# Per-engine interleaving of expert work with attention: Vector and Sync run some expert tasks later than the other engines

A Trainium2 kernel in raw Bass, reviewed for correctness before it was run.

## The reference

~~~python
import numpy as np
import jax
import jax.numpy as jnp
def _softmax(x, axis=-1):
    return jax.nn.softmax(x, axis=axis)
def _gelu(x):
    return jax.nn.gelu(x, approximate=True)
def _silu(x):
    return jax.nn.silu(x)
def _sigmoid(x):
    return jax.nn.sigmoid(x)
def _layernorm(x, axis=-1, eps=1e-05):
    m = jnp.mean(x, axis=axis, keepdims=True)
    v = jnp.var(x, axis=axis, keepdims=True)
    return (x - m) / jnp.sqrt(v + eps)
def _scatter_add(tgt, idx, src, axis=0):
    return tgt.at[idx].add(src)
def _segment_sum(src, seg, n):
    return jax.ops.segment_sum(src, seg, n)
kernel_name = 'mk_seq_preln_d1_jaxref_r4_3eaa76'
def setup_inputs(seed: int=0):
    np.random.seed(seed)
    _w = jnp.asarray
    def _L0_attn_setup():
        import jax, jax.numpy as jnp
        import numpy as np
        D = 256
        H = 8
        NUM_LEVELS = 3
        CHUNK0 = 128
        OVERLAP = 64
        def _mha(x, Win, bin_, Wout, bout):
            B, T, _ = x.shape
            dh = D // H
            qkv = x @ Win.T + bin_
            q, k, v = jnp.split(qkv, 3, axis=-1)
            q = q.reshape(B, T, H, dh)
            k = k.reshape(B, T, H, dh)
            v = v.reshape(B, T, H, dh)
            scale = 1.0 / jnp.sqrt(jnp.asarray(dh, x.dtype))
            scores = jnp.einsum('bqhd,bkhd->bhqk', q, k) * scale
            attn = jax.nn.softmax(scores, axis=-1)
            out = jnp.einsum('bhqk,bkhd->bqhd', attn, v).reshape(B, T, D)
            return out @ Wout.T + bout
        def _forward(x, params):
            B, L, _ = x.shape
            chunk = min(CHUNK0, L)
            cur = x
            for level in range(NUM_LEVELS):
                stride = chunk - OVERLAP
                outs = [_mha(cur[:, i:min(i + chunk, L)], *params[level]) for i in range(0, L, stride)]
                cur = jnp.concatenate(outs, axis=1)[:, :L]
                chunk *= 2
            return cur
        key = jax.random.key(seed)
        ks = jax.random.split(key, 1 + 4 * NUM_LEVELS)
        inp = {'x': jax.random.normal(ks[0], (4, 2048, D), dtype=jnp.float32)}
        for l in range(NUM_LEVELS):
            k0, k1, k2, k3 = ks[1 + 4 * l:5 + 4 * l]
            inp[f'Win{l}'] = jax.random.normal(k0, (3 * D, D), dtype=jnp.float32) * 0.02
            inp[f'bin{l}'] = jax.random.normal(k1, (3 * D,), dtype=jnp.float32) * 0.02
            inp[f'Wout{l}'] = jax.random.normal(k2, (D, D), dtype=jnp.float32) * 0.02
            inp[f'bout{l}'] = jax.random.normal(k3, (D,), dtype=jnp.float32) * 0.02
        return inp
    _L0_attn_in = _L0_attn_setup()
    def _L0_ffn_setup():
        import jax, jax.numpy as jnp
        import numpy as np
        E = 8
        K = 2
        key = jax.random.key(seed)
        ks = jax.random.split(key, 8)
        B, T, d = (4, 512, 256)
        h = 4 * d // E
        s = 0.02
        X = jax.random.normal(ks[0], (B, T, d), jnp.float32)
        routing_W = jax.random.normal(ks[1], (E, d), jnp.float32) * s
        expert_bias = jnp.zeros((E,), jnp.float32)
        sW1 = jax.random.normal(ks[2], (d, h), jnp.float32) * s
        sb1 = jnp.zeros((h,), jnp.float32)
        sW2 = jax.random.normal(ks[3], (h, d), jnp.float32) * s
        sb2 = jnp.zeros((d,), jnp.float32)
        rW1 = jax.random.normal(ks[4], (E, d, h), jnp.float32) * s
        rb1 = jnp.zeros((E, h), jnp.float32)
        rW2 = jax.random.normal(ks[5], (E, h, d), jnp.float32) * s
        rb2 = jnp.zeros((E, d), jnp.float32)
        return dict(X=X, routing_W=routing_W, expert_bias=expert_bias, sW1=sW1, sb1=sb1, sW2=sW2, sb2=sb2, rW1=rW1, rb1=rb1, rW2=rW2, rb2=rb2)
    _L0_ffn_in = _L0_ffn_setup()
    _d = {'L0_attn_x': _L0_attn_in['x'], 'L0_attn_Win0': _L0_attn_in['Win0'], 'L0_attn_bin0': _L0_attn_in['bin0'], 'L0_attn_Wout0': _L0_attn_in['Wout0'], 'L0_attn_bout0': _L0_attn_in['bout0'], 'L0_attn_Win1': _L0_attn_in['Win1'], 'L0_attn_bin1': _L0_attn_in['bin1'], 'L0_attn_Wout1': _L0_attn_in['Wout1'], 'L0_attn_bout1': _L0_attn_in['bout1'], 'L0_attn_Win2': _L0_attn_in['Win2'], 'L0_attn_bin2': _L0_attn_in['bin2'], 'L0_attn_Wout2': _L0_attn_in['Wout2'], 'L0_attn_bout2': _L0_attn_in['bout2'], 'L0_ffn_routing_W': _L0_ffn_in['routing_W'], 'L0_ffn_expert_bias': _L0_ffn_in['expert_bias'], 'L0_ffn_sW1': _L0_ffn_in['sW1'], 'L0_ffn_sb1': _L0_ffn_in['sb1'], 'L0_ffn_sW2': _L0_ffn_in['sW2'], 'L0_ffn_sb2': _L0_ffn_in['sb2'], 'L0_ffn_rW1': _L0_ffn_in['rW1'], 'L0_ffn_rb1': _L0_ffn_in['rb1'], 'L0_ffn_rW2': _L0_ffn_in['rW2'], 'L0_ffn_rb2': _L0_ffn_in['rb2']}
    _x0 = _d['L0_attn_x']
    _d['L0_attn_x'] = jax.random.normal(jax.random.fold_in(jax.random.key(seed), 1), (8, 1024, 256), dtype=_x0.dtype)
    del _x0
    return _d
def reference(L0_attn_x, L0_attn_Win0, L0_attn_bin0, L0_attn_Wout0, L0_attn_bout0, L0_attn_Win1, L0_attn_bin1, L0_attn_Wout1, L0_attn_bout1, L0_attn_Win2, L0_attn_bin2, L0_attn_Wout2, L0_attn_bout2, L0_ffn_routing_W, L0_ffn_expert_bias, L0_ffn_sW1, L0_ffn_sb1, L0_ffn_sW2, L0_ffn_sb2, L0_ffn_rW1, L0_ffn_rb1, L0_ffn_rW2, L0_ffn_rb2):
    def _L0_attn_ref(x, Win0, bin0, Wout0, bout0, Win1, bin1, Wout1, bout1, Win2, bin2, Wout2, bout2):
        import jax, jax.numpy as jnp
        import numpy as np
        D = 256
        H = 8
        NUM_LEVELS = 3
        CHUNK0 = 128
        OVERLAP = 64
        def _mha(x, Win, bin_, Wout, bout):
            B, T, _ = x.shape
            dh = D // H
            qkv = x @ Win.T + bin_
            q, k, v = jnp.split(qkv, 3, axis=-1)
            q = q.reshape(B, T, H, dh)
            k = k.reshape(B, T, H, dh)
            v = v.reshape(B, T, H, dh)
            scale = 1.0 / jnp.sqrt(jnp.asarray(dh, x.dtype))
            scores = jnp.einsum('bqhd,bkhd->bhqk', q, k) * scale
            attn = jax.nn.softmax(scores, axis=-1)
            out = jnp.einsum('bhqk,bkhd->bqhd', attn, v).reshape(B, T, D)
            return out @ Wout.T + bout
        def _forward(x, params):
            B, L, _ = x.shape
            chunk = min(CHUNK0, L)
            cur = x
            for level in range(NUM_LEVELS):
                stride = chunk - OVERLAP
                outs = [_mha(cur[:, i:min(i + chunk, L)], *params[level]) for i in range(0, L, stride)]
                cur = jnp.concatenate(outs, axis=1)[:, :L]
                chunk *= 2
            return cur
        params = [(Win0, bin0, Wout0, bout0), (Win1, bin1, Wout1, bout1), (Win2, bin2, Wout2, bout2)]
        return _forward(x, params)
    def _L0_ffn_ref(X, routing_W, expert_bias, sW1, sb1, sW2, sb2, rW1, rb1, rW2, rb2):
        import jax, jax.numpy as jnp
        import numpy as np
        E = 8
        K = 2
        B, T, d = X.shape
        shared = jax.nn.silu(X @ sW1 + sb1) @ sW2 + sb2
        logits = jnp.einsum('btd,ed->bte', X, routing_W) + expert_bias
        activation = jnp.sqrt(jax.nn.softplus(logits))
        top_vals, top_idx = jax.lax.top_k(activation, K)
        combine = jnp.sum(jax.nn.one_hot(top_idx, E, dtype=X.dtype) * top_vals[..., None], axis=-2)
        Xf = X.reshape(-1, d)
        cf = combine.reshape(-1, E)
        hdn = jax.nn.silu(jnp.einsum('nd,edh->enh', Xf, rW1) + rb1[:, None, :])
        y = jnp.einsum('enh,ehd->end', hdn, rW2) + rb2[:, None, :]
        routed = jnp.einsum('ne,end->nd', cf, y).reshape(B, T, d)
        return shared + routed
    x = L0_attn_x
    x = x + _L0_attn_ref(_layernorm(x, axis=-1), L0_attn_Win0, L0_attn_bin0, L0_attn_Wout0, L0_attn_bout0, L0_attn_Win1, L0_attn_bin1, L0_attn_Wout1, L0_attn_bout1, L0_attn_Win2, L0_attn_bin2, L0_attn_Wout2, L0_attn_bout2)
    x = x + _L0_ffn_ref(_layernorm(x, axis=-1), L0_ffn_routing_W, L0_ffn_expert_bias, L0_ffn_sW1, L0_ffn_sb1, L0_ffn_sW2, L0_ffn_sb2, L0_ffn_rW1, L0_ffn_rb1, L0_ffn_rW2, L0_ffn_rb2)
    return x
_drawn_inputs = setup_inputs
def setup_inputs(seed=0):
    import zlib
    import numpy as np
    out = dict(_drawn_inputs(seed))
    spreads = {'L0_ffn_expert_bias': (0.0, 0.8),
     'L0_ffn_sb1': (0.0, 2.0),
     'L0_ffn_sb2': (0.0, 2.0),
     'L0_ffn_rb1': (0.0, 2.0),
     'L0_ffn_rb2': (0.0, 2.0)}
    factors = {'L0_attn_Win0': 8.0,
     'L0_attn_bin0': 8.0,
     'L0_attn_Wout0': 8.0,
     'L0_attn_bout0': 8.0,
     'L0_attn_Win1': 8.0,
     'L0_attn_bin1': 8.0,
     'L0_attn_Wout1': 8.0,
     'L0_attn_bout1': 8.0,
     'L0_attn_Win2': 8.0,
     'L0_attn_bin2': 4.592,
     'L0_attn_Wout2': 5.248,
     'L0_attn_bout2': 64.0,
     'L0_ffn_routing_W': 8.0,
     'L0_ffn_sW1': 24.86,
     'L0_ffn_sW2': 8.0,
     'L0_ffn_rW1': 8.0,
     'L0_ffn_rW2': 8.0}
    for name, (base, spread) in spreads.items():
        noise = np.random.default_rng([zlib.crc32(name.encode()), seed]).standard_normal(out[name].shape)
        drawn = base * np.exp(spread * noise) if base else spread * noise
        out[name] = jnp.asarray(drawn.astype(out[name].dtype))
    for name, factor in factors.items():
        out[name] = (out[name] * factor).astype(out[name].dtype)
    return out
~~~

## The kernel before

This version passed the check below.

Parts that the change does not touch are left out, as marked.

~~~python
from contextlib import ExitStack
import concourse.bass as bass
from concourse import mybir
from concourse.alu_op_type import AluOpType as ALU
F32 = mybir.dt.float32
F32R = mybir.dt.float32r
U32 = mybir.dt.uint32
ACT = mybir.ActivationFunctionType
AX_X = mybir.AxisListType.X
P = 128
BANK = 512
LN_EPS = 1e-5
OVERLAP = 64
SENTINEL = -3.0e38
EXP_TANH = "exp_and_others"
W_STEP, W_NORM, W_SMAX, W_DENSE, W_STACK, W_LEVEL = (1, 1, 1.5), 2, (0.3, 1, 1.5), 0.4, 8, 4
LOG1P_TERMS = (13, 11, 9, 7, 5, 3)
class Level:
    def __init__(self, width, out_len):
        self.width = width
        self.stride = width - OVERLAP
        self.windows = -(-out_len // width)
        self.out_len = out_len
        self.tokens = (self.windows - 1) * self.stride + width
        self.ktiles = width // P
        self.heads_per_item = BANK // width
        self.items = 4 // self.heads_per_item
        self.per_unit = BANK // width
        self.units = [list(range(u, min(u + self.per_unit, self.windows)))
                      for u in range(0, self.windows, self.per_unit)]
        self.vtiles = self.windows * self.ktiles
    def queries(self, w):
        return min(self.width, self.out_len - w * self.width)
    def unit_len(self, u):
        return sum(self.queries(w) for w in self.units[u])
    def steps(self, u):
        return [(w, kt) for w in self.units[u] for kt in range(self.ktiles)]
    def key_chunks(self):
        return [(c, min(BANK, self.tokens - c)) for c in range(0, self.tokens, BANK)]
def make_levels(seq, width0, n):
    widths = [width0 << i for i in range(n)]
    out_len, levels = seq, []
    for w in reversed(widths):
        lev = Level(w, out_len)
        levels.append(lev)
        out_len = lev.tokens
    return levels[::-1]
def attention_plan(levels, out_tiles):
    plan = [("T1", kt) for kt in range(2)] + [("HOOK", 1)]
    for l, lev in enumerate(levels):
        for hg in range(2):
            for c in range(len(lev.key_chunks())):
                plan += [("K", l, hg, c), ("HOOK", W_DENSE)]
        for u in range(2):
            for hg in range(2):
                plan += [("Q", l, hg, u), ("HOOK", W_DENSE)]
        for v in range(0, lev.vtiles, 2):
            plan += [("V", l, v), ("HOOK", W_DENSE)]
        plan.append(("HOOK", W_STACK))
        if l == len(levels) - 1:
            plan.append(("L1",))
# ... lines 62 to 93 left out
    for t in range(0, out_tiles, 2):
        plan.append(("OP", t))
    return plan
def expert_plan(groups, pairs):
    plan = [("F1", 0), ("FN", 0), ("T2", 0), ("LG", 0), ("LT", 0), ("TP", 0), ("CW", 0), ("GAP", 0), ("CT", 0)]
    for g in range(groups):
        more = g + 1 < groups
        for p in range(pairs):
            plan.append(("W1", g, p))
            if more and p in (1, 3):
                plan.append(("F1" if p == 1 else "FN", g + 1))
        plan += [("T2", g + 1), ("LG", g + 1)] if more else []
        plan.append(("W2", g, 0))
        plan += [("LT", g + 1), ("TP", g + 1), ("CW", g + 1), ("GAP", g + 1)] if more else []
        plan.append(("W2", g, 1))
        plan += [("CT", g + 1)] if more else []
    return plan
COST = dict(F1=0, FN=0, T2=0.5, LG=0.7, LT=0.2, TP=0, CW=0, GAP=0, CT=0.3, W1=1.6, W2=4)
LATENCY = {("F1", "FN"): 2, ("FN", "T2"): 1.5, ("T2", "LG"): 2, ("LG", "LT"): 1.5, ("LT", "TP"): 1,
           ("CW", "GAP"): 4, ("GAP", "CT"): 4, ("GAP", "W2"): 0, ("CT", "W1"): 2, ("W1", "W1"): 1,
           ("W1", "W2"): 2.5, ("TP", "CW"): 0.5}
def place_tasks(tasks, hooks):
    scale = sum(COST[t[0]] for t in tasks) / sum(hooks)
    def price(room, some):
        load = sum(COST[t[0]] for t in some)
        stall = sum(LATENCY.get((a[0], c[0]), 0) for a, c in zip(some, some[1:]))
        return (load - room * scale) ** 2 + 2.0 * stall
    best = {0: (0.0, None)}
    trail = []
    for room in hooks:
        new = {}
        for i, (v, _) in best.items():
            for j in range(i, min(i + 6, len(tasks)) + 1):
                w = v + price(room, tasks[i:j])
                if j not in new or w < new[j][0]:
                    new[j] = (w, i)
        trail.append(new)
        best = new
    j, out_ = len(tasks), []
    for new in reversed(trail):
        i = new[j][1]
        out_.append([t for t in tasks[i:j] if t[0] != "GAP"])
        j = i
    return out_[::-1]
def block_kernel(nc, x, winT, wout0, wout1, woutT, bins, bouts, wrT, ebias,
                 sw1, sb1, sw2, sb2, rw1, rb1T, rw2, rb2, out):
    B, L, D = x.shape
    H, E = rb1T.shape
    HEADS, DH = 8, 32
    SCALE = float(DH) ** -0.5
    KD = D // P
    TT = L // P
    E1 = E + 1
    C3 = 3 * E1
    GT = 2
    G = TT // GT
    GN = GT * P
    PAIRS = (E1 + 1) // 2
    levels = make_levels(L, 128, 3)
    assert KD == 2 and HEADS == 8 and H == P and all(len(v.units) == 2 for v in levels)
    LT0 = levels[0].tokens // P
    attn = attention_plan(levels, TT)
    tasks = expert_plan(G, PAIRS)
    experts = [task for task in tasks if task[0] != "GAP"]
    at_hook = place_tasks(tasks, [op[1] for op in attn if op[0] == "HOOK"])
    A_KINDS = ("T1", "K", "Q", "V", "S", "MT", "OP")
    a_items = [op for op in attn if op[0] in A_KINDS]
    a_index = {op: i for i, op in enumerate(a_items)}
    NA = len(a_items)
    a_by_act = [op for op in a_items if op[0] == "V"]
    a_by_dve = [op for op in a_items if op[0] != "V"]
    a_act_no = {op: i + 1 for i, op in enumerate(a_by_act)}
    a_dve_no = {op: i + 1 for i, op in enumerate(a_by_dve)}
    hi_ops = [op for op in a_items if op[0] in ("T1", "K", "Q")]
    hi_no = {op: i + 1 for i, op in enumerate(hi_ops)}
    st_items = [op for op in attn if op[0] == "ST"]
    st_no = {op: i + 1 for i, op in enumerate(st_items)}
    NST = len(st_items)
    pv_ops = [op for op in attn if op[0] == "PV"]
    pv_no = {op: i + 1 for i, op in enumerate(pv_ops)}
    NPV = len(pv_ops)
    norm_no = {op: i + 1 for i, op in enumerate([op for op in attn if op[0] == "NORM"])}
    NN = len(norm_no)
    mt_no = {op: i + 1 for i, op in enumerate([op for op in attn if op[0] == "MT"])}
    NM = len(mt_no)
    f_items = []
    for op in experts:
        if op[0] in ("T2", "LG", "LT", "CT", "W2"):
            f_items.append(op)
        if op[0] == "W1":
            f_items += [("CB",) + op[1:], op]
    f_index = {op: i for i, op in enumerate(f_items)}
    NF = len(f_items)
    f_act_no = {op: i + 1 for i, op in enumerate([op for op in f_items if op[0] in ("LG", "CB")])}
    f_dve_no = {op: i + 1 for i, op in enumerate([op for op in f_items if op[0] not in ("LG", "CB")])}
    NFA, NFD = len(f_act_no), len(f_dve_no)
    assert NA % 2 == 0 and NST % 2 == 0 and NPV % 2 == 0 and NF % 2 == 0
    STACK = 12 * 16
    NL = len(levels)
    MAXPOS = max(v.windows * v.width for v in levels)
    MAXTOK = max(v.tokens for v in levels)
    with ExitStack() as ctx:
        def sb(name, shape, dt=F32):
            return ctx.enter_context(nc.sbuf_tensor(name, shape, dt))
        def sem(name):
            return ctx.enter_context(nc.semaphore(name))
# ... lines 200 to 262 left out
        def bank(name):
            return ctx.enter_context(nc.psum_tensor(name, [P, BANK], F32))
# ... lines 265 to 301 left out
        N_SP = len(LOG1P_TERMS) + 7
        N_TOP = 2 + 1 + 2
        def wait(eng, s, b, per_batch, n, apart=False):
            v = b * per_batch + n
            if not isinstance(v, int) or v > 0:
                eng.wait_ge(s, v)
            if apart and not isinstance(v, int):
                eng.sem_inc(passed, 1)
        def streams(engine_loop, body):
            body(0, None)
            body(1, 0)
            with engine_loop(2, B - 1) as i:
                body(i, i - 1)
            body(B - 1, B - 2)
            body(None, B - 1)
        def walk(attn_op, expert_op, ba, bf):
            k = 0
            if isinstance(ba, int) and ba == 0:
                attn_op(("L1",), 0)
                attn_op(("L1a",), 0)
                attn_op(("L1b",), 0)
            if ba is None:
                for op in experts:
                    expert_op(op, bf)
                return
            for op in attn:
                if op[0] == "HOOK":
                    if bf is not None:
                        for f in at_hook[k]:
                            expert_op(f, bf)
                    k += 1
                elif op[0] in ("L1", "L1a", "L1b"):
                    if not (isinstance(ba, int) and ba == B - 1):
                        attn_op(op, ba + 1)
                else:
                    attn_op(op, ba)
        def spread(col, n):
            return bass.AP(tensor=col.tensor, offset=col.offset, ap=[col.ap[0], [0, n]])
        def heads_of(l, i):
            n = levels[l].heads_per_item
            return range(i * n, (i + 1) * n)
        stage0 = kpack[:, :, :, :].rearrange("p a b c -> p (a b c)")
        stage1 = qpack[:, :, :, :, :].rearrange("p a u b c -> p (a u b c)")
        win_st = [stage0[:, i * 2 * 768:(i + 1) * 2 * 768].rearrange("p (k n) -> p k n", k=2) for i in range(2)]
        wout_st = [stage0[:, 3072:3584].rearrange("p (k n) -> p k n", k=2),
                   stage0[:, 3584:4096].rearrange("p (k n) -> p k n", k=2)]
        win2_st = stage1[:, 0:1536].rearrange("p (k n) -> p k n", k=2)
        woutT_st = [stage1[:, 1536 + i * 512:2048 + i * 512].rearrange("p (k n) -> p k n", k=2) for i in range(3)]
        bins_st = stage1[:, 3072:3072 + 18].rearrange("p (l m) -> p l m", l=3)
        bouts_st = stage1[:, 3096:3096 + 6].rearrange("p (l m) -> p l m", l=3)
        wr_st = stage1[:, 3104:3120].rearrange("p (k n) -> p k n", k=2)
# ... lines 353 to 358 left out
        N_W = 0
# ... lines 360 to 391 left out
        ALL_LOADS = 16 * len(loads)
        @block.sync
        def _(sp_):
            for dst, src in loads:
                sp_.dma_start(dst, src).then_inc(s_w, 16)
            sp_.wait_ge(s_b2, 2)
            sp_.dma_start(b2_st[0:2 * E1, :].bitcast(F32), b2_hi[0:2 * E1, :]).then_inc(s_b2, 16)
            sp_.dma_start(b2_st[2 * E1:C3, :].bitcast(F32), b2_lo[2 * E1:C3, :]).then_inc(s_b2, 16)
            def attn_op(op, b):
                kind = op[0]
                if kind == "L1":
                    wait(sp_, a_ready, b, NA, 2 - NA)
                    sp_.dma_start(xln[:, :, :], x[b][0:LT0 * P].rearrange("(t p) d -> p t d", p=P))\
                        .then_inc(xln_in, 16)
                if op == ("S", NL - 1, 1, 0, 0):
                    wait(sp_, stack_k, b, NL * STACK, NL * STACK)
                    sp_.dma_start(xres[:, :, :], x[b].rearrange("(t p) d -> p t d", p=P)).then_inc(xres_in, 16)
                if kind == "K" and op == [o for o in a_items if o[0] == "K" and o[1] == op[1]][-1]:
                    wait(sp_, a_dve, b, len(a_by_dve), a_dve_no[op])
                    n = levels[op[1]].tokens
                    for r, part in enumerate((0, 0, 1)):
                        for g in range(4):
                            sp_.dma_start(kst[32 * r:32 * r + 32, g:8:4, 0:n].bitcast(F32),
                                          kpack[32 * g:32 * g + 32, part, :, 0:n]).then_inc(stack_k, 16)
                if kind == "Q" and op == [o for o in a_items if o[0] == "Q" and o[1] == op[1]][-1]:
                    wait(sp_, a_dve, b, len(a_by_dve), a_dve_no[op])
                    for r, part in enumerate((0, 1, 0)):
                        for g in range(4):
                            sp_.dma_start(
                                qst[32 * r:32 * r + 32, :, :, :].bitcast(F32)
                                .rearrange("p u h q -> p (u h) q")[:, g:16:4, :],
                                qpack[32 * g:32 * g + 32, part, :, :, :].rearrange("p u b q -> p (u b) q")).then_inc(stack_q, 16)
                if kind == "MT":
                    _, l, n = op
                    u, hg = n // 2, n % 2
                    wait(sp_, a_dve, b, len(a_by_dve), a_dve_no[op])
                    for r, src in ((96, nm_hi), (97, nm_lo)):
                        dst = qst[r:r + 1, u, 4 * hg:4 * hg + 4, :]
                        sp_.dma_start(dst.bitcast(F32), src).then_inc(rows_in, 16)
            def expert_op(op, b):
                if op[0] == "W2" and op[2] == GT - 1:
                    g = op[1]
                    wait(sp_, f_dve, b, NFD, f_dve_no[op])
                    sp_.dma_start(out[b].rearrange("(t p) d -> p t d", p=P)[:, g * GT:(g + 1) * GT, :],
                                  x1[:, g * GT:(g + 1) * GT, :]).then_inc(out_done, 16)
            streams(sp_.Fori, lambda ba, bf: walk(attn_op, expert_op, ba, bf))
            sp_.wait_ge(out_done, 16 * B * G)
        @block.gpsimd
        def _(pool):
            gp = nc.gpsimd
            gp.memset(ident[:, :], 0.0).then_inc(s_prep_pool, 1)
            gp.memset(ones[:, :], 1.0).then_inc(s_prep_pool, 1)
            gp.memset(mhalf[:, :], -0.5).then_inc(s_prep_pool, 1)
            gp.memset(half[:, :, :], 0.5).then_inc(s_prep_pool, 1)
            gp.memset(mone[:, :], -1.0).then_inc(s_prep_pool, 1)
            gp.memset(lgp[:, :, :], SENTINEL).then_inc(s_prep_pool, 1)
            gp.memset(m8[:, :, :], SENTINEL).then_inc(s_prep_pool, 1)
            pool.wait_ge(s_prep_pool, 7)
            gp.affine_select(out=ident[:, :], in_=ident[:, :], compare_op=ALU.not_equal, fill=1.0,
                             base=0, pattern=[[-1, P]], channel_multiplier=1).then_inc(s_prep_pool, 1)
            seltmp = x1[0:C3, 3, 0:E1]
            gp.memset(seltmp, 0.0).then_inc(s_prep_pool, 1)
            pool.wait_ge(s_prep_pool, 9)
            gp.affine_select(out=seltmp, in_=seltmp, compare_op=ALU.not_equal, fill=1.0,
                             base=0, pattern=[[-1, E1]], channel_multiplier=1).then_inc(s_prep_pool, 1)
            pool.wait_ge(s_prep_pool, 10)
            gp.affine_select(out=seltmp, in_=seltmp, compare_op=ALU.not_equal, fill=1.0,
                             base=-E1, pattern=[[-1, E1]], channel_multiplier=1).then_inc(s_prep_pool, 1)
            pool.wait_ge(s_prep_pool, 11)
            gp.tensor_copy(sel[:, :], seltmp).then_inc(s_prep_pool, 1)
            for col, val in ((E, 1.0), (E1 + E, 0.0), (2 * E1 + E, 1.0)):
                gp.tensor_scalar(cst[:, :, col:col + 1], half[:, :, 0:1], 2.0 * val, None, ALU.mult)\
                    .then_inc(s_prep_pool, 1)
            def attn_op(op, b):
                if op == ("L1a",):
                    wait(pool, ag1, b, LT0, LT0, apart=True)
                    gp.tensor_scalar(rs1[:, :], mv1[:, :, 1], LN_EPS, None, ALU.add).then_inc(rs1_add, 1)
                    wait(pool, rs1_add, b, 1, 1)
                    gp.tensor_tensor(rs1[:, :], rs1[:, :], mhalf[:, 0:LT0], ALU.pow).then_inc(rs1_pow, 1)
                if op == ("NORM", NL - 1, 0):
                    wait(pool, xres_in, b, 16, 16)
                    if isinstance(b, int) and b == 0:
                        pool.wait_ge(s_prep_dve, N_DVE_PREP)
                    gp.tensor_tensor(xres[:, :, :], xres[:, :, :],
                                     bass.AP(tensor=brow[:, :].tensor, offset=brow[:, :].offset,
                                             ap=[brow[:, :].ap[0], [0, TT], [1, D]]),
                                     ALU.add).then_inc(xb_done, 1)
                if op[0] == "NORM":
                    _, l, n = op
                    u, hg = n // 2, n % 2
                    cu = levels[l].unit_len(u)
                    wait(pool, on_hi, b, NN, norm_no[op])
                    gp.tensor_tensor(xt_lo[:, hg, u * BANK:u * BANK + cu], o_n[:, 0:cu],
                                     xt_hi[:, hg, u * BANK:u * BANK + cu].bitcast(F32), ALU.subtract)\
                        .then_inc(on_lo, 1)
            def expert_op(op, b):
                g = op[1]
                if op[0] == "F1":
                    wait(pool, ag2, b, G * GT, (g + 1) * GT, apart=True)
                    gp.tensor_scalar(rs2[:, :], mv2[:, :, 1], LN_EPS, None, ALU.add).then_inc(rs2_add, 1)
                    wait(pool, rs2_add, b, G, g + 1)
                    gp.tensor_tensor(rs2[:, :], rs2[:, :], mhalf[:, 0:GT], ALU.pow).then_inc(rs2_pow, 1)
                if op[0] == "CW":
                    wait(pool, sp_c, b, G * N_SP, (g + 1) * N_SP)
                    gp.tensor_tensor(cw[:, 0, :, :], sp[:, 5, :, :], half[:, :, :], ALU.pow).then_inc(cw_c, 1)
                    wait(pool, cw_c, b, G * 5, g * 5 + 1)
                    wait(pool, mask_done, b, G, g + 1)
                    gp.tensor_tensor(cw[:, 1, :, :], cw[:, 0, :, :], mask[:, :, :], ALU.mult).then_inc(cw_c, 1)
                    wait(pool, cw_c, b, G * 5, g * 5 + 2, apart=True)
                    gp.tensor_copy(cst[:, :, 0:E], cw[:, 1, :, :]).then_inc(cw_c, 1)
                    gp.tensor_copy(cst[:, :, 2 * E1:2 * E1 + E], cw[:, 1, :, :]).then_inc(cw_c, 1)
                    wait(pool, cw_c, b, G * 5, g * 5 + 4)
                    gp.tensor_tensor(cst[:, :, E1:E1 + E], cw[:, 1, :, :], cst[:, :, 0:E].bitcast(F32),
                                     ALU.subtract).then_inc(cw_c, 1)
            streams(pool.Fori, lambda ba, bf: walk(attn_op, expert_op, ba, bf))
        N_PE_PREP = 2 * 2 * 2 + 2 * 1 + 2 * 1 + 1
        @block.scalar
        def _(act):
            ac = nc.scalar
            act.wait_ge(s_w, ALL_LOADS)
            n = [0]
            ac.activation(wl_hi[:, 0, :, :], win_st[0], ACT.Copy).then_inc(s_prep_act, 1)
            ac.activation(w1_hi[:, :, :], w1_st, ACT.Copy).then_inc(s_prep_act, 1)
            ac.activation(wo_hi[:, :, :], woutT_st[2], ACT.Copy).then_inc(s_prep_act, 1)
            ac.activation(wr_hi[:, :, :], wr_st, ACT.Copy).then_inc(s_prep_act, 1)
            ac.activation(b1h[:, :], b1c[:, :], ACT.Copy, scale=0.5).then_inc(s_prep_act, 1)
            k = 0
            for l in (1, 2):
                for m in range(2):
                    for c0, cn in ((0, 512), (512, 256)):
                        bk = a_bank[k % 2]
                        act.wait_ge(s_prep_pe, prep_pe_no[("C", l, m, c0)])
                        ac.activation(wl_hi[:, l, m, c0:c0 + cn], bk[:, 0:cn], ACT.Copy).then_inc(s_prep_act, 1)
                        k += 1
            def attn_op(op, b):
                kind = op[0]
                if kind in ("T1", "K", "Q", "V"):
                    i = a_index[op]
                    bk = a_bank[i % 2]
                    wait(act, a_ready, b, NA, i + 1)
                if kind == "T1":
                    ac.activation(xt_hi[:, op[1], 0:LT0 * P], bk[:, 0:LT0 * P], ACT.Copy).then_inc(hi_done, 1)
# ... lines 534 to 548 left out
                if kind == "ST":
                    _, l, nn, j, i = op
                    lev = levels[l]
                    w, kt = lev.steps(nn // 2)[j]
                    k, step = st_no[op], pv_no[("PV", l, nn, j)]
                    gs = heads_of(l, i)
                    qv = lev.queries(w)
                    src = st_bank[(k - 1) % 2][:, :].rearrange("p (g q) -> p g q", q=lev.width)[:, :, 0:qv]
                    dst = probs[:, (step - 1) % 2, :].rearrange("p (g q) -> p g q", g=4)[:, gs[0]:gs[-1] + 1, 0:qv]
                    wait(act, st_ready, b, NST, k)
                    wait(act, pv_done, b, NPV, step - 2)
                    ac.activation(dst, src, ACT.Exp, scale=SCALE).then_inc(exp_done, 1)
            def expert_op(op, b):
                g = op[1]
                if op[0] == "T2":
                    i = f_index[op]
                    wait(act, f_ready, b, NF, i + 1)
                    ac.activation(x2_hi[:, :, :], f_bank[i % 2][:, :].rearrange("p (k n) -> p k n", k=KD),
                                  ACT.Copy).then_inc(x2hi_done, 1)
                if op[0] == "LG":
                    i = f_index[op]
                    wait(act, f_ready, b, NF, i + 1)
                    ac.activation(lgt, f_bank[i % 2][0:E, 0:GN], ACT.Identity, bias=ebc[:, 0:1])\
                        .then_inc(f_act, 1)
                if op[0] == "CW":
                    wait(act, f_dve, b, NFD, f_dve_no[("LT", g)])
                    ac.activation(sp[:, 0, :, :], lgp[:, :, 0:E], ACT.Abs).then_inc(abs_done, 1)
                    wait(act, abs_done, b, G, g + 1)
                    ac.activation(sp[:, 1, :, :], sp[:, 0, :, :], ACT.Exp, scale=-1.0).then_inc(e_done, 1)
                if op[0] == "W1":
                    p = op[2]
                    es = range(2 * p, min(2 * p + 2, E1))
                    i, ic = f_index[op], f_index[("CB",) + op[1:]]
                    wait(act, f_ready, b, NF, ic + 1)
                    ac.activation(hs[:, es[0]:es[-1] + 1, :],
                                  f_bank[ic % 2][:, 0:len(es) * GN].rearrange("p (e n) -> p e n", n=GN),
                                  ACT.Copy).then_inc(f_act, 1)
                    wait(act, f_ready, b, NF, i + 1)
                    wait(act, f_dve, b, NFD, f_dve_no[op] - 2)
                    for j, e in enumerate(range(2 * p, min(2 * p + 2, E1))):
                        ac.activation(th[:, p % 2, j, :], f_bank[i % 2][:, j * GN:(j + 1) * GN], ACT.Tanh,
                                      bias=b1h[:, e:e + 1], scale=0.5).then_inc(th_done, 1)
            ac.preload_act_table_set(EXP_TANH)
            streams(act.Fori, lambda ba, bf: walk(attn_op, expert_op, ba, bf))
        @block.vector
        def _(dve):
            ve = nc.vector
            dve.wait_ge(s_w, ALL_LOADS)
            dve.wait_ge(s_prep_act, 4)
            ve.tensor_tensor(wl_lo[:, 0, :, :], win_st[0], wl_hi[:, 0, :, :].bitcast(F32), ALU.subtract)\
                .then_inc(s_prep_dve, 1)
            ve.tensor_tensor(w1_lo[:, :, :], w1_st, w1_hi[:, :, :].bitcast(F32), ALU.subtract)\
                .then_inc(s_prep_dve, 1)
            ve.tensor_tensor(wo_lo[:, :, :], woutT_st[2], wo_hi[:, :, :].bitcast(F32), ALU.subtract)\
                .then_inc(s_prep_dve, 1)
            ve.tensor_tensor(wr_lo[:, :, :], wr_st, wr_hi[:, :, :].bitcast(F32), ALU.subtract)\
                .then_inc(s_prep_dve, 1)
            ve.tensor_scalar(w2_sb[:, :, :], w2_sb[:, :, :], 0.5, None, ALU.mult).then_inc(s_prep_dve, 1)
            ve.tensor_copy(bcol[:, 0, :], bins_st[:, 0, :]).then_inc(s_prep_dve, 1)
            ve.tensor_copy(b2_hi.bitcast(F32R), b2_stg).then_inc(s_b2, 1)
# ... lines 609 to 644 left out
            assert done == N_DVE_PREP
            def attn_op(op, b):
                kind = op[0]
                if kind == "L1a":
# ... lines 649 to 687 left out
                if kind == "MT":
                    wait(dve, rows_in, b, 32 * NM, 32 * (mt_no[op] - 1))
                    ve.tensor_scalar(nm_hi.bitcast(F32R), bk[0:16, 0:P], -1.0, None, ALU.mult).then_inc(nmh_done, 1)
                    wait(dve, nmh_done, b, NM, mt_no[op])
                    ve.scalar_tensor_tensor(nm_lo.bitcast(F32R), bk[0:16, 0:P], -1.0, nm_hi,
                                            ALU.mult, ALU.subtract).then_inc(a_dve, 1)
                if kind == "NORM":
                    _, l, n = op
                    u, hg = n // 2, n % 2
                    cu = levels[l].unit_len(u)
                    wait(dve, pv_done, b, NPV, pv_no[("PV", l, n, len(levels[l].steps(u)) - 1)])
                    wait(dve, on_lo, b, NN, norm_no[op] - 1)
                    c3, nb = 3 * (norm_no[op] - 1), cu // DH
# ... lines 701 to 712 left out
                if kind == "OP":
# ... lines 714 to 717 left out
                    ve.tensor_tensor(x1[:, t:t + 2, :], bk[:, :].rearrange("p (t d) -> p t d", t=2),
                                     xres[:, t:t + 2, :], ALU.add).then_inc(a_dve, 1)
            def expert_op(op, b):
                g = op[1]
                if op[0] == "F1":
# ... lines 723 to 757 left out
                if op[0] == "CW":
# ... lines 759 to 766 left out
                    wait(dve, e_done, b, G, g + 1)
                    link(ve.tensor_scalar(den, e, 2.0, None, ALU.add))
                    link(ve.reciprocal(den, den))
                    link(ve.scalar_tensor_tensor(zz, e, 2.0, den, ALU.mult, ALU.mult))
                    link(ve.scalar_tensor_tensor(z2, zz, 0.25, zz, ALU.mult, ALU.mult))
                    link(ve.tensor_scalar(acc, z2, 1.0 / 15, None, ALU.mult))
                    for k in LOG1P_TERMS:
                        link(ve.scalar_tensor_tensor(acc, acc, 1.0 / k, z2, ALU.add, ALU.mult))
# ... lines 775 to 777 left out
                if op[0] == "CT":
                    i = f_index[op]
                    wait(dve, f_ready, b, NF, i + 1)
                    ve.tensor_copy(ct[:, :], f_bank[i % 2][0:C3, 0:GN]).then_inc(f_dve, 1)
                if op[0] == "W1":
                    p = op[2]
                    es = range(2 * p, min(2 * p + 2, E1))
                    i = f_index[op]
                    wait(dve, th_done, b, G * E1, g * E1 + es[-1] + 1)
                    wait(dve, f_act, b, NFA, f_act_no[("CB",) + op[1:]])
                    ve.scalar_tensor_tensor(th[:, p % 2, 0:len(es), :], th[:, p % 2, 0:len(es), :], 1.0,
                                            hs[:, es[0]:es[-1] + 1, :],
                                            ALU.add, ALU.mult).then_inc(t1_done, 1)
                    wait(dve, t1_done, b, G * PAIRS, g * PAIRS + p + 1)
                    for j, e in enumerate(es):
                        last = ve.scalar_tensor_tensor(hs[:, e, :], f_bank[i % 2][:, j * GN:(j + 1) * GN],
                                                       b1c[:, e:e + 1], th[:, p % 2, j, :], ALU.add, ALU.mult)
                    last.then_inc(f_dve, 1)
                if op[0] == "W2":
                    i = f_index[op]
                    wait(dve, f_ready, b, NF, i + 1)
                    t = g * GT + op[2]
                    ve.tensor_tensor(x1[:, t, :], f_bank[i % 2][:, 0:D], x1[:, t, :], ALU.add).then_inc(f_dve, 1)
            streams(dve.Fori, lambda ba, bf: walk(attn_op, expert_op, ba, bf))
        @block.tensor
        def _(pe):
            te = nc.tensor
            pe.wait_ge(s_w, ALL_LOADS)
            for l in (1, 2):
                bin_prev, dn = (bins_st[:, 0, :], 6) if l == 1 else (bcol[:, 1, :], 8)
                wi = win_st[1] if l == 1 else win2_st
                if l == 2:
                    pe.wait_ge(s_prep_dve, 6 + 2 + 4)
                for m in range(2):
                    for k in range(KD):
                        last = te.matmul(f_bank[0][:, m:m + 1], woutT_st[l - 1][:, k, m * P:(m + 1) * P],
                                         bin_prev[:, 4 + k:5 + k], start=(k == 0), stop=(k == KD - 1))
                last.then_inc(s_prep_pe, 1)
                pe.wait_ge(s_prep_dve, {1: 7, 2: 13}[l])
# ... lines 817 to 865 left out
            def three_pass(dst, lh, ll, rh, rl):
# ... lines 867 to 871 left out
                return last
            def attn_op(op, b):
                kind = op[0]
                if kind in A_KINDS:
# ... lines 876 to 896 left out
                if kind == "Q":
# ... lines 898 to 906 left out
                    three_pass(bk[:, 0:nw * lev.width].rearrange("p (w q) -> p w q", w=nw),
                               lambda k: wl_hi[:, l, k, cols], lambda k: wl_lo[:, l, k, cols],
                               lambda k: windows(xt_hi, k), lambda k: windows(xt_lo, k)).then_inc(a_ready, 1)
                if kind == "V":
                    _, l, v = op
# ... lines 912 to 978 left out
                if kind == "OP":
# ... lines 980 to 987 left out
                    last.then_inc(a_ready, 1)
            def expert_op(op, b):
                g = op[1]
                if op not in f_index:
                    return
                if op[0] == "W1":
# ... lines 994 to 998 left out
                    free_f(b, ic)
                    for j, e in enumerate(es):
                        last = te.matmul(f_bank[ic % 2][:, j * GN:(j + 1) * GN], spread(sel[:, e:e + 1], P), ct[:, :],
                                         start=True, stop=True)
# ... lines 1003 to 1005 left out
                free_f(b, i)
                if op[0] == "T2":
                    wait(pe, xn2_done, b, G * GT, (g + 1) * GT)
                    for k in range(KD):
# ... lines 1010 to 1013 left out
                if op[0] == "LG":
                    wait(pe, f_dve, b, NFD, f_dve_no[("T2", g)])
                    three_pass(bk[0:E, 0:GN], lambda k: wr_hi[:, k, :], lambda k: wr_lo[:, k, :],
                               lambda k: x2_hi[:, k, :], lambda k: x2_lo[:, k, :]).then_inc(f_ready, 1)
                if op[0] == "LT":
                    wait(pe, f_act, b, NFA, f_act_no[("LG", g)], apart=True)
# ... lines 1020 to 1022 left out
                if op[0] == "CT":
# ... lines 1024 to 1026 left out
                    last.then_inc(f_ready, 1)
                if op[0] == "W1":
                    for j, e in enumerate(es):
                        cols = slice(e * H, (e + 1) * H)
                        last = three_pass(bk[:, j * GN:(j + 1) * GN],
                                          lambda k: w1_hi[:, k, cols], lambda k: w1_lo[:, k, cols],
                                          lambda k: x2_hi[:, k, :], lambda k: x2_lo[:, k, :])
                    last.then_inc(f_ready, 1)
                if op[0] == "W2":
                    wait(pe, f_dve, b, NFD, f_dve_no[("W1", g, PAIRS - 1)])
                    t = op[2]
                    for e in range(E1):
                        te.matmul(bk[:, 0:D], hs[:, e, t * P:(t + 1) * P], w2_sb[:, e, :],
                                  start=(e == 0), stop=False)
                    last = te.matmul(bk[:, 0:D], ct[:, t * P:(t + 1) * P], b2_st[:, :], start=False, stop=True)
                    last.then_inc(f_ready, 1)
            streams(pe.Fori, lambda ba, bf: walk(attn_op, expert_op, ba, bf))
prep_pe_no, prep_dve_c = {}, []
for _l in (1, 2):
    prep_pe_no[("t", _l)] = len(prep_pe_no) + 1
    prep_pe_no[("b", _l)] = len(prep_pe_no) + 1
    for _m in range(2):
        for _c in (0, 512):
            prep_pe_no[("C", _l, _m, _c)] = len(prep_pe_no) + 1
            prep_dve_c.append(6 + 2 * _l + len(prep_dve_c) + 1)
prep_pe_no[("r",)] = len(prep_pe_no) + 1
N_DVE_PREP = 6 + 12 + 2 + 1 + 3
def kernel(**inputs):
    import numpy as np
    import concourse.bacc as bacc
    from concourse.bass_utils import run_bass_kernel_spmd as run
    nc = bacc.Bacc("TRN2", target_bir_lowering=False, num_devices=1, dynamic_dma_scratch_size=1024)
    arrays = {}
    def dram(name, a):
        a = np.ascontiguousarray(a)
        arrays[name] = a
        return nc.dram_tensor(name, a.shape, mybir.dt.from_np(a.dtype), kind="ExternalInput").ap()
    a = {k: np.asarray(v) for k, v in inputs.items()}
    x = a["L0_attn_x"]
    args = [
# ... lines 1067 to 1080 left out
        nc.dram_tensor("out", x.shape, F32, kind="ExternalOutput").ap(),
    ]
    block_kernel(nc, *args)
    r = run(nc, [arrays], core_ids=[0])
    return r.results[0]["out"]
~~~

## The change

The kernel runs attention of one batch interleaved with the expert layer of the previous batch, with expert tasks placed at hooks in the attention plan. The change flattens plan and tasks into one step list. It then gives the Vector engine a variant in which the last T2, W1 or W2 task of a hook runs after up to `LAG` K, Q or S evacuations. Vector thereby frees the attention banks first instead of waiting for expert matmuls just issued. Sync gets a matching variant, so that its output DMA does not hold up the stack and row DMAs that attention needs.

~~~diff
--- before.py
+++ after.py
@@ -13,8 +13,9 @@
 OVERLAP = 64
 SENTINEL = -3.0e38
 EXP_TANH = "exp_and_others"
 W_STEP, W_NORM, W_SMAX, W_DENSE, W_STACK, W_LEVEL = (1, 1, 1.5), 2, (0.3, 1, 1.5), 0.4, 8, 4
+LAG = 2
 LOG1P_TERMS = (13, 11, 9, 7, 5, 3)
 class Level:
     def __init__(self, width, out_len):
         self.width = width
@@ -134,8 +135,31 @@
         i = new[j][1]
         out_.append([t for t in tasks[i:j] if t[0] != "GAP"])
         j = i
     return out_[::-1]
+def merged(attn, at_hook):
+    steps, k = [], 0
+    for op in attn:
+        if op[0] == "HOOK":
+            steps += [("expert", task, n == len(at_hook[k]) - 1) for n, task in enumerate(at_hook[k])]
+            steps.append(("hook",))
+            k += 1
+        else:
+            steps.append(("attention", op))
+    return steps
+def late(steps, kinds, pace, lag):
+    steps, i = list(steps), 0
+    while i < len(steps):
+        st = steps[i]
+        if st[0] == "expert" and st[2] and st[1][0] in kinds:
+            j, seen = i + 2, 0
+            while j < len(steps) and seen < lag and steps[j][0] == "attention":
+                seen += steps[j][1][0] in pace
+                j += 1
+            steps[i:j] = steps[i + 1:j] + [("expert", st[1], False)]
+        else:
+            i += 1
+    return steps
 def block_kernel(nc, x, winT, wout0, wout1, woutT, bins, bouts, wrT, ebias,
                  sw1, sb1, sw2, sb2, rw1, rb1T, rw2, rb2, out):
     B, L, D = x.shape
     H, E = rb1T.shape
@@ -154,9 +178,11 @@
     LT0 = levels[0].tokens // P
     attn = attention_plan(levels, TT)
     tasks = expert_plan(G, PAIRS)
     experts = [task for task in tasks if task[0] != "GAP"]
-    at_hook = place_tasks(tasks, [op[1] for op in attn if op[0] == "HOOK"])
+    steps = merged(attn, place_tasks(tasks, [op[1] for op in attn if op[0] == "HOOK"]))
+    vector_steps = late(steps, ("W1", "W2", "T2"), ("K", "Q", "S"), LAG)
+    sync_steps = late(steps, ("W2",), (), 1)
     A_KINDS = ("T1", "K", "Q", "V", "S", "MT", "OP")
     a_items = [op for op in attn if op[0] in A_KINDS]
     a_index = {op: i for i, op in enumerate(a_items)}
     NA = len(a_items)
@@ -313,29 +339,21 @@
             with engine_loop(2, B - 1) as i:
                 body(i, i - 1)
             body(B - 1, B - 2)
             body(None, B - 1)
-        def walk(attn_op, expert_op, ba, bf):
-            k = 0
+        def walk(steps, attn_op, expert_op, ba, bf):
             if isinstance(ba, int) and ba == 0:
-                attn_op(("L1",), 0)
-                attn_op(("L1a",), 0)
-                attn_op(("L1b",), 0)
-            if ba is None:
-                for op in experts:
-                    expert_op(op, bf)
-                return
-            for op in attn:
-                if op[0] == "HOOK":
-                    if bf is not None:
-                        for f in at_hook[k]:
-                            expert_op(f, bf)
-                    k += 1
-                elif op[0] in ("L1", "L1a", "L1b"):
-                    if not (isinstance(ba, int) and ba == B - 1):
+                for op in (("L1",), ("L1a",), ("L1b",)):
+                    attn_op(op, 0)
+            for step in steps:
+                if step[0] == "expert" and bf is not None:
+                    expert_op(step[1], bf)
+                if step[0] == "attention" and ba is not None:
+                    op = step[1]
+                    if op[0] not in ("L1", "L1a", "L1b"):
+                        attn_op(op, ba)
+                    elif not (isinstance(ba, int) and ba == B - 1):
                         attn_op(op, ba + 1)
-                else:
-                    attn_op(op, ba)
         def spread(col, n):
             return bass.AP(tensor=col.tensor, offset=col.offset, ap=[col.ap[0], [0, n]])
         def heads_of(l, i):
             n = levels[l].heads_per_item
@@ -433,9 +451,9 @@
                     g = op[1]
                     wait(sp_, f_dve, b, NFD, f_dve_no[op])
                     sp_.dma_start(out[b].rearrange("(t p) d -> p t d", p=P)[:, g * GT:(g + 1) * GT, :],
                                   x1[:, g * GT:(g + 1) * GT, :]).then_inc(out_done, 16)
-            streams(sp_.Fori, lambda ba, bf: walk(attn_op, expert_op, ba, bf))
+            streams(sp_.Fori, lambda ba, bf: walk(sync_steps, attn_op, expert_op, ba, bf))
             sp_.wait_ge(out_done, 16 * B * G)
         @block.gpsimd
         def _(pool):
             gp = nc.gpsimd
@@ -502,9 +520,9 @@
                     gp.tensor_copy(cst[:, :, 2 * E1:2 * E1 + E], cw[:, 1, :, :]).then_inc(cw_c, 1)
                     wait(pool, cw_c, b, G * 5, g * 5 + 4)
                     gp.tensor_tensor(cst[:, :, E1:E1 + E], cw[:, 1, :, :], cst[:, :, 0:E].bitcast(F32),
                                      ALU.subtract).then_inc(cw_c, 1)
-            streams(pool.Fori, lambda ba, bf: walk(attn_op, expert_op, ba, bf))
+            streams(pool.Fori, lambda ba, bf: walk(steps, attn_op, expert_op, ba, bf))
         N_PE_PREP = 2 * 2 * 2 + 2 * 1 + 2 * 1 + 1
         @block.scalar
         def _(act):
             ac = nc.scalar
@@ -588,9 +606,9 @@
                     for j, e in enumerate(range(2 * p, min(2 * p + 2, E1))):
                         ac.activation(th[:, p % 2, j, :], f_bank[i % 2][:, j * GN:(j + 1) * GN], ACT.Tanh,
                                       bias=b1h[:, e:e + 1], scale=0.5).then_inc(th_done, 1)
             ac.preload_act_table_set(EXP_TANH)
-            streams(act.Fori, lambda ba, bf: walk(attn_op, expert_op, ba, bf))
+            streams(act.Fori, lambda ba, bf: walk(steps, attn_op, expert_op, ba, bf))
         @block.vector
         def _(dve):
             ve = nc.vector
             dve.wait_ge(s_w, ALL_LOADS)
@@ -797,9 +815,9 @@
                     i = f_index[op]
                     wait(dve, f_ready, b, NF, i + 1)
                     t = g * GT + op[2]
                     ve.tensor_tensor(x1[:, t, :], f_bank[i % 2][:, 0:D], x1[:, t, :], ALU.add).then_inc(f_dve, 1)
-            streams(dve.Fori, lambda ba, bf: walk(attn_op, expert_op, ba, bf))
+            streams(dve.Fori, lambda ba, bf: walk(vector_steps, attn_op, expert_op, ba, bf))
         @block.tensor
         def _(pe):
             te = nc.tensor
             pe.wait_ge(s_w, ALL_LOADS)
@@ -1039,9 +1057,9 @@
                         te.matmul(bk[:, 0:D], hs[:, e, t * P:(t + 1) * P], w2_sb[:, e, :],
                                   start=(e == 0), stop=False)
                     last = te.matmul(bk[:, 0:D], ct[:, t * P:(t + 1) * P], b2_st[:, :], start=False, stop=True)
                     last.then_inc(f_ready, 1)
-            streams(pe.Fori, lambda ba, bf: walk(attn_op, expert_op, ba, bf))
+            streams(pe.Fori, lambda ba, bf: walk(steps, attn_op, expert_op, ba, bf))
 prep_pe_no, prep_dve_c = {}, []
 for _l in (1, 2):
     prep_pe_no[("t", _l)] = len(prep_pe_no) + 1
     prep_pe_no[("b", _l)] = len(prep_pe_no) + 1
~~~

## The check

The check is the build for the chip, then a run in the instruction-level simulator with its race detector on. The run must end, and the outputs must be finite and agree with the reference within bounds. The ways it can end:

A. it passes
B. a data race: two accesses to the same memory (SBUF, PSUM or DRAM) that nothing orders, a PSUM bank conflict among them
C. a semaphore race: a wait that different increments can meet, or an increment or clear that is not ordered with a wait and can change what the wait sees
D. deadlock or hang: instructions wait on each other for ever, whether the build finds the cycle, the simulator stops, or the run times out
E. NaN or inf turns up in an output or on the way
F. wrong values: finite, but they differ from the reference by more than the check allows
G. a read of memory that was never written or still holds another tile's data, or an access out of bounds
H. the build refuses the kernel: no space, an operand or instruction that the hardware rules do not allow, or a check of the builder such as low-precision accumulation
I. the chip stops the program with an error

## The review, before the run

**Walk rewrite.** `merged` emits every hook's tasks in order and a `("hook",)` marker even for an empty hook. Prologue L1 ops, `bf=None`, `ba=None` and the skip of L1 at `B - 1` match the old code. Safe.

**Expert order.** `late` stops at the next expert or hook, so no expert passes another. The numbering in `f_dve_no`, the increments per trip and the ACT wait `f_dve_no[op] - 2` still hold.

**f_bank, th, hs, ct.** PE's `free_f` for an item waits on an expert consumer that ACT (for LG and CB) or Vector runs before the next expert. ACT's CB write into `hs` follows PE's W2 through `f_ready`. CT is not delayed and still follows W2. Safe.

**Deadlock in mid-plan.** Vector now runs attention op A before expert E. A needs PE and ACT to pass E. Apart from waits on each other, their shown parts of T2, W1 and W2 wait only for earlier Vector experts. PE's LG, which needs Vector's T2, is a later expert. Safe.

**Sync in mid-plan.** `out` waits for `f_dve_no[op]`. Sync's W2 moves to the next hook or expert, at least as far as Vector's. The K, Q, MT and xres DMAs in between are therefore issued first. Safe.

**Tail of the plan: the least trusted place.** The plan ends with `for t in range(0, out_tiles, 2): plan.append(("OP", t))`, with no hook among or after these ops. The last expert of all is `("W2", 3, 1)` (G = 4, GT = 2). If the final hook holds any task, that one is its last, with `st[2]` true and W2 in `kinds`.

`late` then scans from `i + 2`. What follows can only be a remnant such as PV or NORM, then OP 0, 2, 4, 6. OP is not in `("K", "Q", "S")`, so `seen` stays 0 and the scan stops only at `j < len(steps)`. W2 lands after all four OPs on Vector. Sync's copy also goes to the end.

OP writes `x1[:, t:t + 2, :]` for batch ba. W2(3,1) must still add into `x1[:, 7, :]` of batch ba-1, and Sync must then store it. OP 6 overwrites tiles 6 and 7, so it must wait on `out_done` for group 3 of the previous batch. That wait must be in left-out lines 714–717, because the old version passed the race detector.

The cycle in `body(1, 0)` would be:
- Vector at OP 6, or already at OP 0 if it waits for the whole batch, needs `out_done` = 16·4 = 64.
- Sync has issued three stores (48) and waits for `f_dve` of W2(3,1).
- Vector's W2(3,1) sits behind OP 6.

No other engine increments either semaphore. The Trainium skill's "Debugging Trainium Hangs" lists such an unsatisfiable set of waits as a usual kernel-level cause. Without the `out_done` wait, the result would be a race or wrong values in x1.

**Is the last hook filled?** `place_tasks` minimises squared misfit per hook. A W2 of cost 4 alone at a hook of scaled room r changes the sum by 16 − 8r, so W2 seeks large hooks. `W_LEVEL = 4` and `W_NORM = 2` are the large ones near a level's end, and the last level's 1.5-weight step hooks suit the last W1s. W2(3,1) at the final hook is therefore likely. Lines 62–93 are hidden. If the DP leaves the final hook empty, its marker stops the scan and the kernel is sound.

The old code could not meet this, because every hook ran before any OP on Vector.

**Shapes, dtypes, numerics, allocation.** Arithmetic, tiles and operands are unchanged, so NaN, bounds and build rules carry over.

Chances: A 0.31, B 0.03, C 0.02, D 0.59, E 0.01, F 0.02, G 0.01, H 0.01, I 0.00.

Forecast: D

## The result

The version deadlocked.

~~~text
DeadlockException: Deadlock detected!
simulate(): machine quiescent with 46 timeline(s) still parked — deadlock:
  core 0 I-11469: parked on DeviceAcquire { device: Engine { engine: PE, component: WAIT_STAGE }, role: OTHER, parts: DeviceParts { mask: 65535, mode: 0 } }
  core 0 I-11469: parked on SemWait { wait: SyncWait { sync_type: semaphore, id: 108, ant_name: Some("a_dve"), wait_mode: sem_ge_imm, wait_value: Some(297), wait_reg: None }, receive_overhead_ns: 29 }
  core 0 I-11470: parked on DeviceAcquire { device: Engine { engine: PE, component: WAIT_STAGE }, role: OTHER, parts: DeviceParts { mask: 65535, mode: 0 } }
  core 0 I-11471: parked on DeviceAcquire { device: Engine { engine: PE, component: WAIT_STAGE }, role: OTHER, parts: DeviceParts { mask: 65535, mode: 0 } }
  core 0 I-11472: parked on DeviceAcquire { device: Engine { engine: PE, component: WAIT_STAGE }, role: OTHER, parts: DeviceParts { mask: 65535, mode: 0 } }
  core 0 I-11473: parked on DeviceAcquire { device: Engine { engine: PE, component: WAIT_STAGE }, role: OTHER, parts: DeviceParts { mask: 65535, mode: 0 } }
  core 0 I-11474: parked on DeviceAcquire { device: Engine { engine: PE, component: WAIT_STAGE }, role: OTHER, parts: DeviceParts { mask: 65535, mode: 0 } }
  core 0 I-11475: parked on DeviceAcquire { device: Engine { engine: PE, component: WAIT_STAGE }, role: OTHER, parts: DeviceParts { mask: 65535, mode: 0 } }
  core 0 I-11476: parked on DeviceAcquire { device: Engine { engine: PE, component: WAIT_STAGE }, role: OTHER, parts: DeviceParts { mask: 65535, mode: 0 } }
  core 0 I-11487:
~~~

## The repair

A later version passed the same check. Against the failing version:

~~~diff
--- before.py
+++ after.py
@@ -146,19 +146,19 @@
         else:
             steps.append(("attention", op))
     return steps
 def late(steps, kinds, pace, lag):
     steps, i = list(steps), 0
     while i < len(steps):
         st = steps[i]
         if st[0] == "expert" and st[2] and st[1][0] in kinds:
             j, seen = i + 2, 0
-            while j < len(steps) and seen < lag and steps[j][0] == "attention":
+            while j < len(steps) and seen < lag and steps[j][0] == "attention" and steps[j][1][0] != "OP":
                 seen += steps[j][1][0] in pace
                 j += 1
             steps[i:j] = steps[i + 1:j] + [("expert", st[1], False)]
         else:
             i += 1
     return steps
 def block_kernel(nc, x, winT, wout0, wout1, woutT, bins, bouts, wrT, ebias,
                  sw1, sb1, sw2, sb2, rw1, rb1T, rw2, rb2, out):
     B, L, D = x.shape
~~~

## Why

**The lines.** In `late`, the scan for a delayed task's new place runs `while j < len(steps) and seen < lag and steps[j][0] == "attention":`. It stops at a hook marker, an expert task, the end of the list, or after `lag` steps of the `pace` kinds. The plan ends with `for t in range(0, out_tiles, 2):` / `plan.append(("OP", t))`, with no hook among those steps. OP is in neither `pace` tuple, so `seen` does not advance there.

The last expert task is `("W2", 3, 1)`: `TT` is 8 and `G` is 4. It is the last task of the last filled hook, and W2 is in `kinds` for Vector and Sync. Where that hook is the final one, as the repair shows below, it slides past OP 0, 2, 4 and 6 to the end of both lists.

**Code order in `body(1, 0)`** (attention of batch 1, experts of batch 0):
- PE uses plain `steps`: W2(3,1) of batch 0, then OP 0, 2, 4, 6 of batch 1.
- Vector: OP 0, 2, 4, 6 of batch 1, then W2(3,1) of batch 0.
- Sync: the stores of groups 0 to 2, then at the end the store of group 3. Its wait is `wait(sp_, f_dve, b, NFD, f_dve_no[op])`.

OP writes `x1[:, t:t + 2, :]`, the buffer whose tile 7 W2(3,1) must still add into and Sync must still store. So Vector's OP must wait for `out_done`; that wait would stand in left-out lines 714–717. A wait for the whole previous batch needs 16·4 = 64, and three stores give 48.

**Who waits for whom.** Vector's OP waits for Sync's fourth store. The store waits for Vector's W2(3,1), which is behind that OP. PE is not in the cycle: it waits for Vector to free an attention bank.

**The message.** It shows PE parked on `a_dve` at `wait_value: Some(297)`. Per batch Vector evacuates T1 2, K 2+4+4, Q 12 and OP 4. If MT occurs once per level, unit and head group, it adds 12. If S occurs once per step and item, as the keys of S and ST suggest, it adds 14+32+64 = 110. That makes 150 per batch and 300 after two. The four OPs of batch 1 are then items 297 to 300, and 297 is OP 0. With `a_bank[i % 2]`, PE's OP 4 reuses the bank of OP 0 and needs exactly that value. So Vector stopped at or before OP 0, which fits a wait for the whole batch better than one per group.

**The repair.** The added `steps[j][1][0] != "OP"` ends the scan at the first OP. Vector's W2(3,1) now comes just before OP 0, after whatever attention steps are left in between. Its `f_dve` increment releases the store, and the store releases OP. This is a cure: the order on Vector again agrees with the data dependence through `x1`. Removing the `out_done` wait would not be a repair, because the batch 0 addition would then meet batch 1 data in `x1`.

It is the only line of the repair. It also moves Sync's W2 earlier, but Sync has no OP work, so the cycle is broken by Vector's list alone (not run with only one list changed). The `walk` rewrite, `merged` and the delays within the plan stay as they were and pass.

Because this line changes something only where a delayed task reaches an OP, the passing run also shows that the final hook did hold W2(3,1).

**Not settled.** The report is cut off before any line of Vector or Sync. The wait in lines 714–717 and the numbers of S and MT items rest on inference. Whether Vector stood at OP 0 depends on those numbers.

## On a chip

Yes: Vector and Sync would wait on each other for ever there too, since the cycle lies in the program's own order of semaphore waits and not in a checker's rule. The Trainium skill's page "Debugging Trainium Hangs" names an unsatisfiable set of semaphore waits as a kernel-level cause of hangs, which the runtime ends with a timeout; no chip run is shown.

## The review in hindsight

The review was right, and it named both the place and the cycle. The deciding step was to run `late` on the end of the plan: "OP is not in `("K", "Q", "S")`, so `seen` stays 0 and the scan stops only at `j < len(steps)`." It then put Vector's and Sync's steps in order and found that the store and OP wait for each other through W2(3,1).

It left two things open. One was whether the final hook is filled; the hook rooms depend on left-out lines, and the repair now shows that it was. The other was whether Vector stops at OP 6 "or already at OP 0"; the value 297 points to OP 0, if S and MT are counted as above.

It did not list PE as a party that stops, only as one that passes the mid-plan steps. PE is where the printed report begins, as a victim: by the same count, its OP 4 needs the bank of OP 0. This does not change the cause.

## What to carry to other kernels

When one engine's instruction order is changed by a scan that moves a step later, run the scan on the end of the list, where the usual stop markers are missing. For every step that can be jumped over, ask whether it waits, through another engine or a DMA, for the step being moved. The engine first named in a deadlock report may only be a victim: work out which item its semaphore value stands for, then look at the engine that should have produced it.
